# A change to a kernel

A Trainium2 kernel in raw Bass. Each change is traced through the code before it is run; then its result is given, and at the end why.

## The inputs

The reference program's inputs, by name, type and shape:

~~~text
L0_attn_resid: float32 [4, 512, 512]
L0_attn_Wq: float32 [512, 512]
L0_attn_Wk: float32 [512, 128]
L0_attn_Wv: float32 [512, 128]
L0_attn_Wo: float32 [512, 512]
L0_ffn_W_gate: float32 [1376, 512]
L0_ffn_W_up: float32 [1376, 512]
L0_ffn_W_down: float32 [512, 1376]
~~~

## The kernel

This version passes the check below. Parts that the changes do not touch are left out, as marked.

~~~python
from contextlib import ExitStack
import concourse.bass as bass
from concourse import mybir
F32 = mybir.dt.float32
F32R = mybir.dt.float32r
BF16 = mybir.dt.bfloat16
AXIS = mybir.AxisListType
ALU = mybir.AluOpType
ACT = mybir.ActivationFunctionType
P = 128
B, T, D = 4, 512, 512
NKV, GROUP, DH = 8, 4, 16
F = 1376
TT, KC = T // P, D // P
QT = D // P
KVW = NKV * DH
FT = -(-F // P)
FW = [min(P, F - P * f) for f in range(FT)]
FIRST = (D + 2 * KVW) // (2 * P)
SCALE = float(DH) ** -0.5
EPS = 1e-5
MASKED = -1.0e30
CHUNK_N = [T - P * c for c in range(TT)]
CHUNK_AT = [sum(CHUNK_N[:c]) for c in range(TT + 1)]
HEADS_OF = [2 if 2 * n <= T else 1 for n in CHUNK_N]
BANK_AT = [sum(GROUP // h for h in HEADS_OF[:i]) for i in range(TT + 1)]
BANKS_OF = BANK_AT[TT]
S_BANKS = 3
ROWS = 3 * DH
PAIR = 2 * ROWS
PAIR_M = PAIR + 2
RING = 4
DMA = 16
MAX_AFTER = 3
PV_LAG, PV_AFTER = 2, (1, 1, 1, 0)
T_AFTER = 3
PIECE_AFTER = ((0, 1, 2, 3), (2, 2, 3, 3), (0, 1, 2, 3), (2, 3, 3, 3))
STATS_SLOT, MEAN_SLOT, APPLY_SLOT = 2, 4, 5
UNIT_SLOT = {7: ("T", 0), 9: ("T", 1), 10: ("T", 2), 11: ("T", 3), 13: ("R", 0), 15: ("R", 1),
             18: ("R", 2), 21: ("V", 0), 23: ("R", 3), 26: ("R", 4)}
SUMS_SLOT, INVERSE_SLOT = 2, 8
WO_HI, WO_LO, O_LOAD, CTX_SCALE, CTX_HI, CTX_LO = 2, 4, 2, 5, 6, 7
LAST_SLOT = {9: ("W", 0), 13: ("W", 1), 17: ("W", 2), 21: ("W", 3), 25: ("T", 0), 26: ("T", 1), 27: ("T", 2),
             28: ("T", 3)}
MEAN_AFTER, NORMAL_AFTER = 2, 3
FFN_HI, FFN_LO = 12, 14
ROTATE_AFTER, HI_AFTER, LO_AFTER = 1, 3, 4
N_ROPE = 1 + QT
def unit_numbers(slots, groups):
    number, n = {}, 0
    for s in range(TT * NKV):
        if s % TT == 0 and s // TT < groups or s in slots:
            number[s] = n
            n += 1
    return number, n
UNIT_NO, UNITS = unit_numbers(UNIT_SLOT, NKV)
V_NO = UNIT_NO[[s for s, u in UNIT_SLOT.items() if u[0] == "V"][0]]
LAST_NO, _ = unit_numbers(LAST_SLOT, NKV - 1)
PRE_DENSE = KC + N_ROPE + 1
PRE_UNITS = PRE_DENSE + 1
PRE_BANKS = 1 + S_BANKS
def positive(count):
    return not isinstance(count, int) or count > 0
class Handover:
    def __init__(self, nc, ctx):
        def sb(name, shape, dt=F32):
            return ctx.enter_context(nc.sbuf_tensor(name, shape, dt))
        def sem(name):
            return ctx.enter_context(nc.semaphore(name))
        self.wo = [sb(f"wo_{p}", [P, KC, D], F32R) for p in ("hi", "lo")]
        self.w = [sb(f"w_{p}", [P, KC, D + 2 * KVW], F32R) for p in ("hi", "lo")]
        self.o_in = sb("o_in", [P, 2, QT, P])
        self.inverse = sb("inverse", [P, 2, QT, P])
        self.x_res = sb("x_res", [P, 2, D])
        self.x = sb("x_in", [P, TT, D])
        self.xn = sb("xn", [P, TT, D])
        self.xt = [sb(f"xt_{p}", [P, KC, T], F32R) for p in ("hi", "lo")]
        self.ident = sb("ident", [P, P])
        self.half = sb("half", [P, TT])
        self.eps = sb("eps", [P, TT])
        self.stats = sb("stats2", [P, 6])
        self.mean_var = sb("mean_var2", [P, 2])
        self.var_eps = sb("var_eps2", [P, 1])
        self.rstd = sb("rstd2", [P, 1])
        self.last_o_stored = sem("last_o_stored")
        self.ctx_scaled = sem("ctx_scaled")
        self.ctx_hi_ready = sem("ctx_hi_ready")
        self.ctx_lo_ready = sem("ctx_lo_ready")
        self.o_loaded = [sem(f"o_loaded{r}") for r in range(2)]
        self.xres_loaded = [sem(f"xres_loaded{r}") for r in range(2)]
        self.ln_stats = sem("ln2_stats")
        self.ln_mean = sem("ln2_mean")
        self.var_ready = sem("var2_ready")
        self.rstd_ready = sem("rstd2_ready")
def load_o(sp, d, to, b, t):
    o = d["o"][b].rearrange("g (j s w) t -> s (g j) w t", j=GROUP, s=2)[0]
    for c in range(KC):
        heads, at = slice(P // DH * c, P // DH * (c + 1)), slice(P * t, P * (t + 1))
        sp.dma_start(to.o_in[:, t % 2, c], o[heads, :, at]).then_inc(to.o_loaded[t % 2], DMA)
        sp.dma_start(to.inverse[:, t % 2, c], d["inverse"][b, heads, at].unsqueeze(1).broadcast_to(
            [P // DH, DH, P])).then_inc(to.o_loaded[t % 2], DMA)
def load_residual(sp, d, to, b, t):
    sp.dma_start(to.x_res[:, t % 2], d["x"][b, P * t:P * (t + 1)]).then_inc(to.xres_loaded[t % 2], DMA)
def scale_ctx(dve, to, b, t):
    r = t % 2
    dve.wait_ge(to.o_loaded[r], 2 * KC * DMA * (TT // 2 * b + t // 2 + 1))
    dve.tensor_tensor(to.o_in[:, r], to.o_in[:, r], to.inverse[:, r], ALU.mult).then_inc(to.ctx_scaled, 1)
def ctx_high(act, to, b, t, parts):
    act.wait_ge(to.ctx_scaled, TT * b + t + 1)
    act.copy(parts[0][:], to.o_in[:, t % 2]).then_inc(to.ctx_hi_ready, 1)
def ctx_low(dve, to, b, t, parts):
    dve.wait_ge(to.ctx_hi_ready, TT * b + t + 1)
    dve.tensor_tensor(parts[1][:], to.o_in[:, t % 2], parts[0][:].bitcast(F32), ALU.subtract
                      ).then_inc(to.ctx_lo_ready, 1)
def add_residual(dve, to, b, t, projected, x1):
    dve.wait_ge(to.xres_loaded[t % 2], DMA * (TT // 2 * b + t // 2 + 1))
    return dve.tensor_tensor(x1[:, t], projected, to.x_res[:, t % 2], ALU.add)
def tile_statistics(dve, to, t, x1):
    dve.bn_stats(to.stats[:], x1[:, t]).then_inc(to.ln_stats, 1)
def tile_mean(dve, to):
    dve.bn_aggr(to.mean_var[:], to.stats[:]).then_inc(to.ln_mean, 1)
def tile_rstd(pool, to, n):
    pool.wait_ge(to.ln_mean, n + 1)
    pool.tensor_tensor(to.var_eps[:], to.mean_var[:, 1:2], to.eps[:, 0:1], ALU.add).then_inc(to.var_ready, 1)
    pool.wait_ge(to.var_ready, n + 1)
    pool.tensor_tensor(to.rstd[:], to.var_eps[:], to.half[:, 0:1], ALU.pow).then_inc(to.rstd_ready, 1)
def tile_normalise(dve, to, b, t, x1):
    dve.wait_ge(to.rstd_ready, TT * b + t + 1)
    return dve.tensor_scalar(to.xn[:, t], x1[:, t], to.mean_var[:, 0:1], to.rstd[:, 0:1], ALU.subtract, ALU.mult)
def row_sums(d, b):
    return d["o"][b].rearrange("g (j s w) (k t) -> s w (g j) k t", j=GROUP, s=2, k=TT)[1, 0]
def row_inverses(d, b):
    return d["inverse"][b].rearrange("h (k t) -> (h k) t", k=TT)
def phase_1(nc, d, to):
    with ExitStack() as ctx:
        def sb(name, shape, dt=F32):
            return ctx.enter_context(nc.sbuf_tensor(name, shape, dt))
        def psum(name, shape):
            return ctx.enter_context(nc.psum_tensor(name, shape, F32))
        def sem(name):
            return ctx.enter_context(nc.semaphore(name))
        ident = to.ident
        ident_b = sb("ident_b", [P, P], BF16)
        mask_q = sb("mask_q", [P, 2, P], BF16)
        half, eps = to.half, to.eps
        cos = sb("cos", [P, T])
        sin = sb("sin", [P, T])
        w_hi, w_lo = to.w
        x_in, xn, (xt_hi, xt_lo) = to.x, to.xn, to.xt
        stats = sb("stats", [P, TT, 6])
        mean_var = sb("mean_var", [P, TT, 2])
        var_eps = sb("var_eps", [P, TT])
        rstd = sb("rstd", [P, TT])
        carrier = sb("carrier", [P, 2, TT])
        rot_c = sb("rot_c", [P, 2, T])
        rot_s = sb("rot_s", [P, 2, T])
        r_hi = sb("r_hi", [P, 2, T], F32R)
        r_lo = sb("r_lo", [P, 2, T], F32R)
        v_next = sb("v_next", [P, TT, KVW])
        v_ones = sb("v_ones", [P, TT, NKV, 2 * DH])
        q_rows = [sb(f"q_rows{r}", [PAIR_M, GROUP, T]) for r in range(RING)]
        k_rows = [sb(f"k_rows{r}", [PAIR_M, T]) for r in range(RING)]
        m_raw = sb("m_raw", [P, 2, TT * GROUP])
        m_parts = sb("m_parts", [P, 2, TT, 2, GROUP])
        m_t = [sb(f"m_t{r}", [2 * GROUP, T]) for r in range(2)]
        probs = sb("probs", [P, 2, GROUP, CHUNK_AT[TT]])
        o_sb = sb("o_sb", [P, 2, T])
        sums = sb("sums", [P, P])
        w_raw = probs[:].rearrange("p r j t -> p (r j t)")[:, 0:KC * (D + 2 * KVW)].rearrange("p (c n) -> p c n", c=KC)
        ps_s = psum("ps_s", [P, S_BANKS, T])
        ps_t = psum("ps_t", [P, S_BANKS, T])
        ps_o = psum("ps_o", [P, T])
        ps_d = psum("ps_d", [P, T])
        def dense_bank(unit):
            if isinstance(unit, int) and unit < PRE_DENSE and unit % PRE_BANKS:
                return ps_t[:, unit % PRE_BANKS - 1]
            return ps_d[:]
        consts_ready = sem("consts_ready")
        const_step = sem("const_step")
        rows_cleared = sem("rows_cleared")
# ... lines 181 to 201 left out
        scores_ready = sem("scores_ready")
        max_done = sem("max_done")
        m_hi_ready = sem("m_hi_ready")
        m_split = sem("m_split")
        m_staged = [sem(f"m_staged{r}") for r in range(2)]
        scores_t_ready = sem("scores_t_ready")
        exp_done = sem("exp_done")
        probs_masked = sem("probs_masked")
# ... lines 210 to 221 left out
        def o_tile(b, g):
            if isinstance(b, int) and b == B - 1 and g == NKV - 1:
                return to.o_in[:, 1].rearrange("p c t -> p (c t)")
            return o_sb[:, g % 2]
        R_STORE = 3 * DMA
        ROW_DMAS = 4 * DMA
        def first_ctx(t):
            return [part[:, t % 2].rearrange("p (c t) -> p c t", c=QT) for part in (r_hi, r_lo)]
        def w_unit(t):
            return LAST_UNIT0 + LAST_NO[[s for s, u in LAST_SLOT.items() if u == ("W", t)][0]]
        block = ctx.enter_context(nc.Block())
        @block.sync
        def _(sp):
            def load_x(b):
                for t in range(TT):
                    sp.dma_start(x_in[:, t], d["x"][b, P * t:P * (t + 1)]).then_inc(x_loaded[t], DMA)
            load_x(0)
            for at, name, width in ((0, "wq", D), (D, "wk", KVW), (D + KVW, "wv", KVW)):
                sp.dma_start(w_raw[:, :, at:at + width],
                             d[name].rearrange("(c p) n -> p c n", p=P)).then_inc(w_loaded, DMA)
            sp.dma_start(cos[:], d["cos"]).then_inc(tables_loaded, DMA)
            sp.dma_start(sin[:], d["sin"]).then_inc(tables_loaded, DMA)
            sp.dma_start(d["wo_raw"], d["wo"]).then_inc(raw_copied, DMA)
            def copy_raw(n):
                name = ("wg", "wu", "wd")[n // 4]
                rows = d[name].shape[0] // 4
                at = slice(rows * (n % 4), rows * (n % 4 + 1))
                sp.dma_start(d[name + "_raw"][at], d[name][at]).then_inc(raw_copied, DMA)
            def store_rotated(b, k):
                sp.wait_ge(r_lo_ready, N_ROPE * b + k + 1)
                to = d["k_parts"][b] if k == 0 else d["q_parts"][b, P // DH * (k - 1):P // DH * k]
                for part, tile in enumerate((r_hi, r_lo, r_hi) if k == 0 else (r_hi, r_hi, r_lo)):
                    sp.dma_start(to[:, part], tile[:, k % 2, :].bitcast(F32)).then_inc(r_stored[k], DMA)
            def stage_rows(b, g, n):
                used = BANKS_OF * (n - RING + 1)
                if not isinstance(used, int):
                    sp.compute_val(used)
                if g == 0:
                    sp.wait_ge(r_stored[0], R_STORE * (b + 1))
                if g % 2 == 0:
                    sp.wait_ge(r_stored[1 + g // 2], R_STORE * (b + 1))
                if positive(used):
                    sp.wait_ge(scores_t_ready, used)
                r = g % RING
                heads = d["q_parts"][b, GROUP * g:GROUP * (g + 1)].rearrange("(i s) p w t -> s (p w) i t", s=2)
                for s in range(2):
                    sp.dma_start(q_rows[r][ROWS * s:ROWS * (s + 1), s:GROUP:2, :], heads[s]
                                 ).then_inc(rows_staged[r], DMA)
                for s in range(2):
                    sp.dma_start(k_rows[r][ROWS * s:ROWS * (s + 1), :],
                                 d["k_parts"][b, g].rearrange("p w t -> (p w) t")).then_inc(rows_staged[r], DMA)
            def stage_max(g, unit):
                sp.wait_ge(dense_evacuated, unit + 1)
                sp.dma_start(q_rows[g % RING][PAIR:PAIR_M], m_t[g % 2][:]).then_inc(m_staged[g % 2], DMA)
            def store_o(b, g):
                sp.wait_ge(o_evacuated, NKV * b + g + 1)
                last = isinstance(b, int) and b == B - 1 and g == NKV - 1
                to_dram = d["o"][b, g] if g >= 0 else d["o"][b - 1, NKV - 1]
                sp.dma_start(to_dram, o_tile(b, g)).then_inc(to.last_o_stored if last else o_stored[g % 2], DMA)
            def load_sums(b):
                for stored in o_stored:
                    sp.wait_ge(stored, DMA * NKV // 2 * (b + 1))
                sp.dma_start(sums[:], row_sums(d, b)).then_inc(sums_loaded, DMA)
            def store_inverse(b):
                sp.wait_ge(inverse_ready, b + 1)
                sp.dma_start(row_inverses(d, b), sums[:]).then_inc(inverse_stored, DMA)
# ... lines 288 to 309 left out
            def iteration(b, has_next):
# ... lines 311 to 313 left out
                unit0 = UNITS * b + PRE_UNITS
                number = UNIT_NO if has_next else LAST_NO
                for slot in range(TT * NKV):
                    g, i = slot // TT, slot % TT
                    if i == 1 and (has_next or g < NKV - 1):
                        stage_max(g + 1, unit0 + number[slot - 1])
                    if i == 1 and (g >= 1 or positive(b)):
                        store_o(b, g - 1)
                    if has_next and UNIT_SLOT.get(slot - LO_AFTER, "-")[0] == "R":
# ... lines 323 to 325 left out
                    if i == 1 and g + 3 >= NKV and has_next:
                        stage_rows(b + 1, g + 3 - NKV, NKV * b + g + 3)
                    if not positive(b) and i >= 2 and g < 6:
                        copy_raw(2 * g + i - 2)
                    if positive(b) and slot == SUMS_SLOT:
                        load_sums(b - 1)
                    if positive(b) and slot == INVERSE_SLOT + 1:
                        store_inverse(b - 1)
                    if not has_next:
                        prepare_batch_0(slot)
                if not has_next:
                    store_o(b, NKV - 1)
            sp.wait_ge(rows_cleared, 2 * RING)
            for k in range(3):
                store_rotated(0, k)
            stage_rows(0, 0, 0)
            stage_rows(0, 1, 1)
            store_rotated(0, 3)
            stage_rows(0, 2, 2)
            store_rotated(0, 4)
            stage_max(0, PRE_UNITS - 1)
            iteration(0, True)
            with sp.Fori(1, B - 1) as b:
                iteration(b, True)
            iteration(B - 1, False)
            for r, stored in enumerate(o_stored):
                sp.wait_ge(stored, DMA * (NKV // 2 * B - r))
            for stored in r_stored:
                sp.wait_ge(stored, R_STORE * B)
            sp.wait_ge(inverse_stored, DMA * (B - 1))
        @block.gpsimd
        def _(pool):
            pool.memset(half[:], -0.5)
            pool.memset(eps[:], EPS)
            pool.memset(v_ones[:], 1.0)
            pool.memset(ident[:], 0.0)
            pool.memset(ident_b[:], 0.0)
            pool.memset(mask_q[:], 0.0).then_inc(const_step, 1)
            pool.wait_ge(const_step, 1)
            for tile in (ident, ident_b):
                nc.gpsimd.affine_select(out=tile[:], in_=tile[:], compare_op=ALU.not_equal, fill=1.0, base=0,
                                        pattern=[[-1, P]], channel_multiplier=1)
            nc.gpsimd.affine_select(out=mask_q[:], in_=mask_q[:], compare_op=ALU.is_ge, fill=MASKED, base=0,
                                    pattern=[[0, 2], [-1, P]], channel_multiplier=1).then_inc(consts_ready, 1)
            pool.wait_ge(consts_ready, 1)
            def layernorm_scale(b):
                pool.wait_ge(ln_mean, TT * (b + 1))
                nc.gpsimd.tensor_tensor(var_eps[:], mean_var[:, :, 1], eps[:], ALU.add).then_inc(var_ready, 1)
                pool.wait_ge(var_ready, b + 1)
                nc.gpsimd.tensor_tensor(rstd[:], var_eps[:], half[:], ALU.pow).then_inc(rstd_ready, 1)
            def rotate(b, k, unit):
                r = k % 2
                pool.wait_ge(dense_evacuated, unit + 1)
                nc.gpsimd.tensor_tensor(rot_s[:, r], rot_s[:, r], sin[:], ALU.mult).then_inc(rope_sin, 1)
                pool.wait_ge(rope_sin, N_ROPE * b + k + 1)
                nc.gpsimd.tensor_tensor(rot_c[:, r], rot_c[:, r], rot_s[:, r], ALU.add).then_inc(rope_done, 1)
            layernorm_scale(0)
            for r in range(RING):
                pool.memset(q_rows[r][0:PAIR], 0.0).then_inc(rows_cleared, 1)
            pool.wait_ge(tables_loaded, 2 * DMA)
            for k in range(N_ROPE):
                rotate(0, k, KC + k)
            def mask_probs(b, g, c):
                n = NKV * b + g
                pool.wait_ge(exp_done, BANKS_OF * n + BANK_AT[c + 1])
                nc.gpsimd.tensor_tensor(carrier[:, g % 2, c:c + 1], half[:, 0:1], half[:, 0:1], ALU.add)
                diagonal = probs[:, g % 2, :, CHUNK_AT[c]:CHUNK_AT[c] + P]
                nc.gpsimd.affine_select(out=diagonal, in_=diagonal, compare_op=ALU.is_ge, fill=0.0, base=0,
                                        pattern=[[0, GROUP], [1, P]], channel_multiplier=-1).then_inc(probs_masked, 1)
            def iteration(b, has_next):
                for slot in range(TT * NKV):
                    if has_next and slot == MEAN_SLOT:
                        layernorm_scale(b + 1)
                    kind, t = LAST_SLOT.get(slot - MEAN_AFTER, "--")
                    if not has_next and kind == "W":
                        tile_rstd(pool, to, t)
                    kind, k = UNIT_SLOT.get(slot - ROTATE_AFTER, "--")
                    if has_next and kind == "R":
                        rotate(b + 1, k, UNITS * b + PRE_UNITS + UNIT_NO[slot - ROTATE_AFTER])
                    mask_probs(b, slot // TT, slot % TT)
            with pool.Fori(0, B - 1) as b:
                iteration(b, True)
            iteration(B - 1, False)
        @block.scalar
        def _(act):
            def xt_high(unit, kc):
                act.wait_ge(dense_ready, unit + 1)
                nc.scalar.copy(xt_hi[:, kc], dense_bank(unit)).then_inc(xt_hi_ready, 1)
            def rotated_high(b, k):
                act.wait_ge(rope_done, N_ROPE * b + k + 1)
                if k >= 2:
                    act.wait_ge(r_stored[k - 2], R_STORE * (b + 1))
                elif not isinstance(b, int):
                    act.wait_ge(r_stored[N_ROPE - 1 - k], R_STORE * b)
                nc.scalar.copy(r_hi[:, k % 2], rot_c[:, k % 2]).then_inc(r_hi_ready, 1)
            def v_evacuate(unit):
                act.wait_ge(dense_ready, unit + 1)
                act.wait_ge(dense_evacuated, unit)
                nc.scalar.copy(v_next[:].rearrange("p t n -> p (t n)"), dense_bank(unit)).then_inc(dense_evacuated, 1)
            def v_place(b, unit):
                act.wait_ge(dense_evacuated, unit + 1)
                nc.scalar.copy(v_ones[:, :, :, 0:DH].rearrange("p t h w -> p (t h) w"),
                               v_next[:].rearrange("p t (h w) -> p (t h) w", w=DH)).then_inc(v_ready, 1)
            def max_evacuate(b, g, unit):
                act.wait_ge(dense_ready, unit + 1)
                if not isinstance(b, int) or b >= 1 or g >= 2:
                    act.wait_ge(m_staged[g % 2], DMA * (NKV // 2 * b + g // 2))
                nc.scalar.copy(m_t[g % 2][:], ps_d[0:2 * GROUP, :]).then_inc(dense_evacuated, 1)
            def exponentials(b, g, c):
                heads = HEADS_OF[c]
                for u in range(GROUP // heads):
                    n = BANKS_OF * (NKV * b + g) + BANK_AT[c] + u
                    if c == 0 and u == 0:
                        if positive(NKV * b + g - 1):
                            act.wait_ge(pv_done, NKV * b + g - 1)
                    act.wait_ge(scores_t_ready, n + 1)
                    nc.scalar.activation(
                        probs[:, g % 2, heads * u:heads * (u + 1), CHUNK_AT[c]:CHUNK_AT[c + 1]],
                        ps_t[:, (BANK_AT[c] + u) % S_BANKS, 0:heads * CHUNK_N[c]].rearrange("p (j t) -> p j t", j=heads),
                        ACT.Exp, scale=SCALE).then_inc(exp_done, 1)
            def o_evacuate(b, g):
                act.wait_ge(pv_done, NKV * b + g + 1)
                if positive(NKV // 2 * b + g // 2):
                    act.wait_ge(o_stored[g % 2], DMA * (NKV // 2 * b + g // 2))
                nc.scalar.copy(o_tile(b, g), ps_o[:]).then_inc(o_evacuated, 1)
            def first_ctx_high(t):
                if t < 2:
                    act.wait_ge(r_stored[N_ROPE - 1 - t], R_STORE * B)
                else:
                    act.wait_ge(dense_ready, w_unit(t - 2) + 1)
                ctx_high(act, to, 0, t, first_ctx(t))
            def iteration(b, has_next):
                unit0 = UNITS * b + PRE_UNITS
                slots, number = (UNIT_SLOT, UNIT_NO) if has_next else (LAST_SLOT, LAST_NO)
                for slot in range(TT * NKV):
                    g, i = slot // TT, slot % TT
# ... lines 462 to 466 left out
                    if i == 1 and (has_next or g < NKV - 1):
                        max_evacuate(b, g + 1, unit0 + number[slot - 1])
                    if i == PV_LAG - 1 and (g >= 1 or positive(b)):
                        o_evacuate(b, g - 1)
                        if g == 0:
# ... lines 472 to 496 left out
            v_evacuate(KC + N_ROPE)
            act.wait_ge(consts_ready, 1)
            v_place(0, KC + N_ROPE)
            max_evacuate(0, 0, PRE_UNITS - 1)
            iteration(0, True)
            with act.Fori(1, B - 1) as b:
                iteration(b, True)
            iteration(B - 1, False)
        @block.vector
        def _(dve):
            swap = [(p + DH // 2) % DH + DH * (p // DH) for p in range(32)]
            def layernorm_stats(b, t):
                dve.wait_ge(x_loaded[t], DMA * (b + 1))
                nc.vector.bn_stats(stats[:, t], x_in[:, t]).then_inc(ln_stats, 1)
            def layernorm_mean():
                for t in range(TT):
                    nc.vector.bn_aggr(mean_var[:, t], stats[:, t]).then_inc(ln_mean, 1)
            def layernorm_apply(b, t):
                dve.wait_ge(rstd_ready, b + 1)
                nc.vector.tensor_scalar(xn[:, t], x_in[:, t], mean_var[:, t, 0:1], rstd[:, t:t + 1],
                                        ALU.subtract, ALU.mult).then_inc(xn_ready, 1)
            def xt_low(b, kc, unit):
                dve.wait_ge(xt_hi_ready, KC * b + kc + 1)
                nc.vector.tensor_tensor(xt_lo[:, kc], dense_bank(unit), xt_hi[:, kc].bitcast(F32),
                                        ALU.subtract).then_inc(dense_evacuated, 1)
            def rope_cos(b, k, unit):
                r = k % 2
                if k >= 2:
                    dve.wait_ge(r_lo_ready, N_ROPE * b + k - 1)
                elif positive(b):
                    dve.wait_ge(r_lo_ready, N_ROPE * b)
                dve.wait_ge(dense_ready, unit + 1)
                nc.vector.tensor_tensor(rot_c[:, r], dense_bank(unit), cos[:], ALU.mult)
            def rope_swap(k, unit):
                nc.vector.stream_shuffle(rot_s[:, k % 2], dense_bank(unit), swap).then_inc(dense_evacuated, 1)
            def rotated_low(b, k):
                r = k % 2
                dve.wait_ge(r_hi_ready, N_ROPE * b + k + 1)
                nc.vector.tensor_tensor(r_lo[:, r], rot_c[:, r], r_hi[:, r].bitcast(F32),
                                        ALU.subtract).then_inc(r_lo_ready, 1)
            def row_max(n, g, i, between=()):
                heads, width = HEADS_OF[i], CHUNK_N[i]
                for u in range(GROUP // heads):
                    at = GROUP * (TT - 1 - i) + heads * u
                    dve.wait_ge(scores_ready, BANKS_OF * n + BANK_AT[i] + u + 1)
                    nc.vector.tensor_reduce(
                        out=m_raw[:, g % 2, at:at + heads], op=ALU.max, axis=AXIS.X,
                        in_=ps_s[:, (BANK_AT[i] + u) % S_BANKS, 0:heads * width].rearrange("p (j t) -> p j t", j=heads)
                    ).then_inc(max_done, 1)
                    if u < len(between):
                        between[u]()
            def split_max(n, g):
                r = g % 2
                raw = m_raw[:, r, :].rearrange("p (q j) -> p q j", j=GROUP)
                hi = m_parts[:, r, :, 0, :]
                lo = m_parts[:, r, :, 1, :]
                dve.wait_ge(max_done, BANKS_OF * (n + 1))
                nc.vector.tensor_copy(hi.bitcast(F32R), raw).then_inc(m_hi_ready, 1)
                dve.wait_ge(m_hi_ready, n + 1)
                nc.vector.tensor_tensor(lo.bitcast(F32R), raw, hi, ALU.subtract).then_inc(m_split, 1)
            def invert_sums(b):
                dve.wait_ge(sums_loaded, DMA * (b + 1))
                if positive(b):
                    dve.wait_ge(inverse_stored, DMA * b)
                nc.vector.reciprocal(sums[:], sums[:]).then_inc(inverse_ready, 1)
            def split_wo(c):
                dve.wait_ge(wo_hi_ready, c + 1)
                nc.vector.tensor_tensor(to.wo[1][:, c], to.wo[1][:, c].bitcast(F32), to.wo[0][:, c].bitcast(F32),
                                        ALU.subtract).then_inc(wo_split, 1)
            def split_ffn(c):
                dve.wait_ge(ffn_hi_ready, c + 1)
                nc.vector.tensor_tensor(w_lo[:, c], w_lo[:, c].bitcast(F32), w_hi[:, c].bitcast(F32), ALU.subtract)
            def first_residual(t):
                dve.wait_ge(dense_ready, w_unit(t) + 1)
                add_residual(dve, to, 0, t, ps_d[:], x_in).then_inc(dense_evacuated, 1)
            def first_statistics(t):
                dve.wait_ge(dense_evacuated, w_unit(t) + 1)
                tile_statistics(dve, to, t, x_in)
            def first_mean(t):
                dve.wait_ge(to.ln_stats, t + 1)
                tile_mean(dve, to)
            def first_normalise(t):
                tile_normalise(dve, to, 0, t, x_in).then_inc(xn_ready, 1)
            def next_work(b, slot, unit0):
# ... lines 581 to 592 left out
                for at, step in ((STATS_SLOT, layernorm_stats), (APPLY_SLOT, layernorm_apply)):
                    if 0 <= slot - at < TT // 2:
                        for t in range(2 * (slot - at), 2 * (slot - at) + 2):
                            work.append(lambda step=step, t=t: step(b + 1, t))
                return work
            def batch_0_work(slot):
                work = []
# ... lines 600 to 610 left out
                for after, step in ((1, first_residual), (1, first_statistics), (MEAN_AFTER, first_mean),
                                    (NORMAL_AFTER, first_normalise)):
                    kind, t = LAST_SLOT.get(slot - after, "--")
                    if kind == "W":
                        work.append(lambda step=step, t=t: step(t))
                return work
            def iteration(b, has_next):
                unit0 = UNITS * b + PRE_UNITS
                for slot in range(TT * NKV):
                    g, i = slot // TT, slot % TT
                    if has_next and slot == MEAN_SLOT:
                        dve.wait_ge(ln_stats, TT * (b + 2))
                    others = next_work(b, slot, unit0) if has_next else batch_0_work(slot)
                    if positive(b) and slot == INVERSE_SLOT:
                        others.append(lambda: invert_sums(b - 1))
                    if has_next or g < NKV - 2:
                        row_max(NKV * b + g + 2, g, i, others)
                        others = others[GROUP // HEADS_OF[i]:]
                        if i == TT - 1:
                            split_max(NKV * b + g + 2, g)
                    for work in others:
                        work()
            for r in range(RING):
                nc.vector.memset(k_rows[r][PAIR:PAIR_M], -1.0).then_inc(rows_cleared, 1)
            for t in range(TT):
                layernorm_stats(0, t)
# ... lines 637 to 647 left out
            for k in range(N_ROPE):
# ... lines 649 to 651 left out
                rope_swap(k, KC + k)
            dve.wait_ge(consts_ready, 1)
            row_max(0, 0, 0, [lambda: rotated_low(0, N_ROPE - 2), lambda: rotated_low(0, N_ROPE - 1)])
            for i in range(1, TT):
# ... lines 656 to 659 left out
            split_max(1, 1)
            iteration(0, True)
            with dve.Fori(1, B - 1) as b:
                iteration(b, True)
            iteration(B - 1, False)
        @block.tensor
        def _(pe):
            PRODUCTS = ((0, 0), (0, 1), (1, 0))
            W, X = (w_hi, w_lo), (xt_hi, xt_lo)
            def bank_free(unit, piece):
                read = unit - PRE_BANKS + 1 if isinstance(unit, int) and unit < PRE_DENSE else unit
                if piece == 0 and positive(read):
                    pe.wait_ge(dense_evacuated, read)
            def transposed_x(b, kc, unit, t):
                if t == 0:
                    pe.wait_ge(xn_ready, TT * (b + 1))
                bank_free(unit, t)
                mm = nc.tensor.transpose(dense_bank(unit)[:, P * t:P * (t + 1)], xn[:, t, P * kc:P * (kc + 1)], ident[:])
                if t == TT - 1:
                    mm.then_inc(dense_ready, 1)
            def project(k, unit, c):
                at = D if k == 0 else P * (k - 1)
                if k == 0 and c == 0:
                    pe.wait_ge(dense_evacuated, unit)
                bank_free(unit, c)
                for n, (w, x) in enumerate(PRODUCTS):
                    mm = nc.tensor.matmul(dense_bank(unit), W[w][:, c, at:at + P], X[x][:, c, :], start=(c == 0 and n == 0),
                                          stop=(c == KC - 1 and n == 2))
                if c == KC - 1:
                    mm.then_inc(dense_ready, 1)
            def project_v(unit, t):
                bank_free(unit, t)
                for c in range(KC):
                    for n, (w, x) in enumerate(PRODUCTS):
                        mm = nc.tensor.matmul(dense_bank(unit)[:, KVW * t:KVW * (t + 1)], X[x][:, c, P * t:P * (t + 1)],
                                              W[w][:, c, D + KVW:D + 2 * KVW], start=(c == 0 and n == 0),
                                              stop=(c == KC - 1 and n == 2))
                if t == TT - 1:
                    mm.then_inc(dense_ready, 1)
            def first_out(t, unit, c):
                if c == 0:
                    pe.wait_ge(to.ctx_lo_ready, t + 1)
                    pe.wait_ge(wo_split, KC)
                bank_free(unit, c)
                for n, (x, w) in enumerate(PRODUCTS):
                    mm = nc.tensor.matmul(ps_d[:], first_ctx(t)[x][:, c, :], to.wo[w][:, c, :],
                                          start=(c == 0 and n == 0), stop=(c == KC - 1 and n == 2))
                if c == KC - 1:
                    mm.then_inc(dense_ready, 1)
            def dense(b, kind, k, unit, piece):
                if kind == "T":
                    transposed_x(b, k, unit, piece)
                elif kind == "W":
                    first_out(k, unit, piece)
                elif kind == "R":
                    project(k, unit, piece)
                else:
                    project_v(unit, piece)
            def scores(b, g, i, j):
                n = NKV * b + g
                r, q = g % RING, TT - 1 - i
                heads, width = HEADS_OF[i], CHUNK_N[i]
                u, place = j // heads, j % heads
                if i == 0 and j == 0:
                    pe.wait_ge(rows_staged[r], ROW_DMAS * (NKV // RING * b + g // RING + 1))
                before = BANKS_OF * n + BANK_AT[i] + u - S_BANKS + 1
                if place == 0 and positive(before):
                    pe.wait_ge(max_done, before)
                out = ps_s[:, (BANK_AT[i] + u) % S_BANKS, width * place:width * (place + 1)]
                nc.tensor.matmul(out, q_rows[r][0:PAIR, j, P * q:P * (q + 1)].bitcast(F32R),
                                 k_rows[r][0:PAIR, 0:width].bitcast(F32R), start=(place == 0), stop=False)
                if place == heads - 1:
                    diagonal = ps_s[:, (BANK_AT[i] + u) % S_BANKS, 0:heads * width].rearrange("p (j t) -> p j t", j=heads)[:, :, P * q:width]
                    nc.tensor.matmul(diagonal, ident_b[:], mask_q[:, 0:heads, :], start=False, stop=True
                                     ).then_inc(scores_ready, 1)
            def transposed_max(n, g, unit):
                pe.wait_ge(m_split, n + 1)
                bank_free(unit, 0)
                for q in range(TT):
                    mm = nc.tensor.transpose(ps_d[0:2 * GROUP, P * q:P * (q + 1)],
                                             m_parts[:, g % 2, q].rearrange("p w j -> p (w j)"), ident[:])
                mm.then_inc(dense_ready, 1)
            def scores_t(b, g, c, j):
                n = NKV * b + g
                r = g % RING
                heads, width = HEADS_OF[c], CHUNK_N[c]
                u, place = j // heads, j % heads
                if c == 0 and j == 0:
                    pe.wait_ge(m_staged[g % 2], DMA * (NKV // 2 * b + g // 2 + 1))
                before = BANKS_OF * n + BANK_AT[c] + u - S_BANKS + 1
                if place == 0 and positive(before):
                    pe.wait_ge(exp_done, before)
                bank = ps_t[:, (BANK_AT[c] + u) % S_BANKS, 0:heads * width].rearrange("p (j t) -> p j t", j=heads)
                mm = nc.tensor.matmul(bank[:, place, :], k_rows[r][:, P * c:P * (c + 1)].bitcast(F32R),
                                      q_rows[r][:, j, P * c:T].bitcast(F32R), start=(place == 0), stop=(place == heads - 1))
                if place == heads - 1:
                    mm.then_inc(scores_t_ready, 1)
            def weighted_v(b, g, c):
                n = NKV * b + g
                pe.wait_ge(probs_masked, TT * n + c + 1)
                if c == 0:
                    if positive(n):
                        pe.wait_ge(o_evacuated, n)
                    if g == 0:
                        pe.wait_ge(v_ready, b + 1)
                for j in range(GROUP):
                    mm = nc.tensor.matmul(ps_o[32 * j:32 * j + 2 * DH, P * c:T], v_ones[:, c, g % NKV, :],
                                          probs[:, g % 2, j, CHUNK_AT[c]:CHUNK_AT[c + 1]],
                                          start=(c == 0), stop=(c == TT - 1))
                if c == TT - 1:
                    mm.then_inc(pv_done, 1)
            def iteration(b, has_next):
                unit0 = UNITS * b + PRE_UNITS
                slots, number = (UNIT_SLOT, UNIT_NO) if has_next else (LAST_SLOT, LAST_NO)
                for slot in range(TT * NKV):
                    g, i = slot // TT, slot % TT
                    kind, k = slots.get(slot, "--")
                    for j in range(GROUP):
                        if has_next or g < NKV - 2:
                            scores(b, g + 2, i, j)
                        scores_t(b, g, i, j)
                        before, c = divmod(slot - PV_LAG, TT)
                        if j == PV_AFTER[c] and (before >= 0 or positive(b)):
                            weighted_v(b, before, c)
                        if i == 0 and j == MAX_AFTER and (has_next or g < NKV - 1):
                            transposed_max(NKV * b + g + 1, g + 1, unit0 + number[slot])
                        if kind == "T" and j == T_AFTER:
                            for t in range(TT):
                                transposed_x(b + 1, k, unit0 + number[slot], t)
                        elif kind in ("R", "V", "W"):
                            for piece in range(4):
                                if PIECE_AFTER[i][piece] == j:
                                    dense(b + 1, kind, k, unit0 + number[slot], piece)
                if not has_next:
                    for c in range(TT - PV_LAG, TT):
                        weighted_v(b, NKV - 1, c)
            pe.wait_ge(consts_ready, 1)
            for unit in range(KC + N_ROPE + 1):
                kind = "T" if unit < KC else "R" if unit < KC + N_ROPE else "V"
                if unit == KC:
                    pe.wait_ge(w_split, KC)
                for piece in range(4):
                    dense(0, kind, unit - KC if kind == "R" else unit, unit, piece)
            for g in range(2):
                for i in range(TT):
                    for j in range(GROUP):
                        scores(0, g, i, j)
                    if g == 1 and i == 1:
                        transposed_max(0, 0, PRE_UNITS - 1)
            iteration(0, True)
            with pe.Fori(1, B - 1) as b:
                iteration(b, True)
            iteration(B - 1, False)
WO_SLOT = 3
def ring_units(has_next):
    units = []
    for f in range(FT):
        units += [("gate", f), ("up", f)]
        if has_next and 0 <= f - WO_SLOT < TT:
            units.append(("wo", f - WO_SLOT))
    if has_next:
        units += [("T", kc) for kc in range(KC)]
    return {u: n for n, u in enumerate(units)}
BANKS = 4
RING_FULL = ring_units(True)
RING_LAST = ring_units(False)
def phase_2(nc, d, to):
    with ExitStack() as ctx:
        def sb(name, shape, dt=F32):
            return ctx.enter_context(nc.sbuf_tensor(name, shape, dt))
        def sem(name):
            return ctx.enter_context(nc.semaphore(name))
# ... lines 832 to 839 left out
        bank = [ctx.enter_context(nc.psum_tensor(f"bank{k}", [P, T], F32)) for k in range(BANKS)]
        ps_y = ctx.enter_context(nc.psum_tensor("ps_y", [P, TT, D], F32))
# ... lines 842 to 864 left out
        def gate_weights(part, c, f):
            if f < FIRST:
                return to.w[part][:, c, P * f:P * (f + 1)]
            return wg[part][:, c, P * (f - FIRST):P * (f - FIRST) + FW[f]]
        def up_weights(part, c, f):
            if f < FIRST:
                return to.w[part][:, c, P * (FIRST + f):P * (FIRST + f + 1)]
            return wu[part][:, c, P * (f - FIRST):P * (f - FIRST) + FW[f]]
        def splits(f):
            return f + 2 * max(f - FIRST, 0)
        block = ctx.enter_context(nc.Block())
        @block.sync
        def _(sp):
            def load_next_o(b, t):
                sp.wait_ge(to.ctx_lo_ready, TT * b + t - 1)
                load_o(sp, d, to, b, t)
            def load_next_residual(b, t):
                if positive(TT * (b - 1) + t - 1):
                    sp.wait_ge(x1_ready, TT * (b - 1) + t - 1)
                load_residual(sp, d, to, b, t)
            def load_ffn(f):
                m, at = FW[f], P * (f - FIRST)
                for w, name in ((wg, "wg_raw"), (wu, "wu_raw")) if f >= FIRST else ():
                    sp.dma_start(w[1][:, :, at:at + m].bitcast(F32),
                                 d[name].rearrange("(c p) n -> p c n", p=P)[:, :, P * f:P * f + m]
                                 ).then_inc(ffn_loaded[f], DMA)
                sp.dma_start(wd[1][0:m, f].bitcast(F32), d["wd_raw"][P * f:P * f + m]).then_inc(ffn_loaded[f], DMA)
            def store_x1(b, t):
                sp.wait_ge(x1_ready, TT * (b - 1) + t + 1)
                sp.dma_start(d["x1"][b, P * t:P * (t + 1)], xn[:, t]).then_inc(x1_stored, DMA)
            def iteration(b, has_next):
                if positive(b):
                    sp.wait_ge(y_stored, TT * DMA * b)
                    sp.wait_ge(x1_stored, TT * DMA * b)
                    sp.dma_start(y[:], d["x1"][b].rearrange("(t p) n -> p t n", p=P)).then_inc(y_loaded, DMA)
                if has_next:
                    if not positive(b):
                        sp.wait_ge(inverse_stored, DMA)
                    for t in range(2):
# ... lines 904 to 930 left out
        def _(pool):
            with pool.Fori(TT, B * TT) as n:
                tile_rstd(pool, to, n)
        @block.scalar
        def _(act):
            def split_ffn_hi(f):
                act.wait_ge(ffn_loaded[f], DMA * (splits(f + 1) - splits(f)))
                m, at = FW[f], P * (f - FIRST)
                for w in (wg, wu) if f >= FIRST else ():
                    nc.scalar.copy(w[0][:, :, at:at + m], w[1][:, :, at:at + m].bitcast(F32)).then_inc(ffn_hi_ready, 1)
                nc.scalar.copy(wd[0][0:m, f], wd[1][0:m, f].bitcast(F32)).then_inc(ffn_hi_ready, 1)
            def ctx_hi(b, t):
                n = TT * (b - 1) + t
                if positive(n):
                    act.wait_ge(wo_done, n)
                ctx_high(act, to, b, t, ctx_t)
            def xt_hi(b, kc, units):
                act.wait_ge(xt_done, KC * (b - 1) + kc + 1)
                nc.scalar.copy(xt[0][:, kc], bank[units["T", kc] % BANKS][:]).then_inc(xt_hi_ready, 1)
            def iteration(b, has_next):
                units = RING_FULL if has_next else RING_LAST
                first = isinstance(b, int) and b == 0
                for f in range(FT):
                    n, m, r = FT * b + f, FW[f], f % 2
                    act.wait_ge(gate_ready, n + 1)
                    if not first or f >= 2:
                        act.wait_ge(h_lo_ready, FT * b if f < 2 else n - 1)
                    nc.scalar.activation(h[0:m, r], bank[units["gate", f] % BANKS][0:m, :], ACT.Silu
                                         ).then_inc(silu_done, 1)
                    act.wait_ge(h_ready, n + 1)
                    if not first or f >= 2:
                        act.wait_ge(down_done, FT * b if f < 2 else n - 1)
                    nc.scalar.copy(h_parts[0][0:m, r], h[0:m, r]).then_inc(h_hi_ready, 1)
                    if first and f + 2 < FT:
# ... lines 965 to 977 left out
        def _(dve):
            def split_ffn_lo(f):
                m, at = FW[f], P * (f - FIRST)
                for k, w in enumerate((wg, wu) if f >= FIRST else ()):
                    dve.wait_ge(ffn_hi_ready, splits(f) + k + 1)
                    nc.vector.tensor_tensor(w[1][:, :, at:at + m], w[1][:, :, at:at + m].bitcast(F32),
                                            w[0][:, :, at:at + m].bitcast(F32), ALU.subtract).then_inc(ffn_split, 1)
                dve.wait_ge(ffn_hi_ready, splits(f + 1))
                nc.vector.tensor_tensor(wd[1][0:m, f], wd[1][0:m, f].bitcast(F32), wd[0][0:m, f].bitcast(F32),
                                        ALU.subtract).then_inc(ffn_split, 1)
            def residual(b, t, units):
                n = TT * (b - 1) + t
                dve.wait_ge(wo_done, n + 1)
                add_residual(dve, to, b, t, bank[units["wo", t] % BANKS][:], xn).then_inc(x1_ready, 1)
                dve.wait_ge(x1_ready, n + 1)
                tile_statistics(dve, to, t, xn)
            def normalise(b, t):
                dve.wait_ge(x1_stored, DMA * (TT * (b - 1) + t + 1))
                tile_normalise(dve, to, b, t, xn).then_inc(xn_ready, 1)
            def xt_lo(b, kc, units):
                k = units["T", kc] % BANKS
                dve.wait_ge(xt_hi_ready, KC * (b - 1) + kc + 1)
                nc.vector.tensor_tensor(xt[1][:, kc], bank[k][:], xt[0][:, kc].bitcast(F32),
                                        ALU.subtract).then_inc(xt_ready, 1)
# ... lines 1002 to 1047 left out
        def _(pe):
            PRODUCTS = ((0, 0), (0, 1), (1, 0))
            def three_products(out, weights, moving, chunks):
                for c in range(chunks):
                    for n, (w, m) in enumerate(PRODUCTS):
                        mm = nc.tensor.matmul(out, weights(w, c), moving(m, c), start=(c == 0 and n == 0),
                                              stop=(c == chunks - 1 and n == 2))
                return mm
            def wait_bank(unit, units, b):
                order = list(units)
                if unit >= BANKS:
                    name, t = order[unit - BANKS]
                    wait_read(name, t, b)
                elif positive(b):
                    name, t = [u for u, q in RING_FULL.items() if q % BANKS == unit % BANKS][-1]
                    wait_read(name, t, b - 1)
            def wait_read(name, t, b):
                if name == "gate":
                    pe.wait_ge(silu_done, FT * b + t + 1)
                elif name == "up":
                    pe.wait_ge(h_ready, FT * b + t + 1)
                elif name == "wo":
                    pe.wait_ge(x1_ready, TT * b + t + 1)
                else:
                    pe.wait_ge(xt_ready, KC * b + t + 1)
            def project_out(b, t, units, at):
                unit = units["wo", t]
                pe.wait_ge(to.ctx_lo_ready, TT * b + t + 1)
                wait_bank(unit, units, at)
                three_products(bank[unit % BANKS][:], lambda w, c: ctx_t[w][:, c, :], lambda m, c: wo[m][:, c, :],
                               KC).then_inc(wo_done, 1)
            def transposed_x(b, kc, units, at):
                unit = units["T", kc]
                pe.wait_ge(xn_ready, TT * b)
                wait_bank(unit, units, at)
                for t in range(TT):
                    mm = nc.tensor.transpose(bank[unit % BANKS][:, P * t:P * (t + 1)],
                                             xn[:, t, P * kc:P * (kc + 1)], to.ident[:])
                mm.then_inc(xt_done, 1)
            def down(b, f):
                n, m, r = FT * b + f, FW[f], f % 2
                if not positive(b):
                    pe.wait_ge(ffn_split, splits(f + 1))
                pe.wait_ge(h_lo_ready, n + 1)
                if f == 0 and (not isinstance(b, int) or b > 0):
                    pe.wait_ge(y_evacuated, TT * b)
                for t in range(TT):
                    for k, (w, p) in enumerate(PRODUCTS):
                        mm = nc.tensor.matmul(ps_y[:, t], h_parts[w][0:m, r, P * t:P * (t + 1)], wd[p][0:m, f, :],
                                              start=(f == 0 and k == 0), stop=(f == FT - 1 and k == 2))
                mm.then_inc(down_done, 1)
            def iteration(b, has_next):
                units = RING_FULL if has_next else RING_LAST
# ... lines 1101 to 1124 left out
def build(nc, d):
    with ExitStack() as ctx:
        handover = Handover(nc, ctx)
        phase_1(nc, d, handover)
        phase_2(nc, d, handover)
def rope_tables():
# ... lines 1131 to 1142 left out
    heads = P // DH
    return (np.tile(np.concatenate([cos, cos]), (heads, 1)).astype(f),
            np.tile(np.concatenate([-sin, sin]), (heads, 1)).astype(f))
def kernel(L0_attn_resid, L0_attn_Wq, L0_attn_Wk, L0_attn_Wv, L0_attn_Wo, L0_ffn_W_gate, L0_ffn_W_up,
# ... lines 1147 to 1156 left out
    for name, a in given.items():
        a = np.ascontiguousarray(a)
        arrays[f"in_{name}"] = a
        d[name] = nc.dram_tensor(f"in_{name}", a.shape, F32, kind="ExternalInput").ap()
    for name, shape in (("q_parts", (B, D // DH, 3, DH, T)), ("k_parts", (B, NKV, 3, DH, T)),
                        ("o", (B, NKV, P, T)), ("inverse", (B, NKV * GROUP, T)), ("x1", (B, T, D)), ("wo_raw", (D, D)), ("wg_raw", (D, F)),
                        ("wu_raw", (D, F)), ("wd_raw", (F, D))):
        d[name] = nc.dram_tensor(f"scratch_{name}", shape, F32, kind="Internal").ap()
    d["out"] = nc.dram_tensor("out", (B, T, D), F32, kind="ExternalOutput").ap()
# ... lines 1166 to 1169 left out
~~~

## The check

Each version is built for the chip and then run in the instruction-level simulator with its race detector on. The run must end, and the outputs must be finite and agree with the reference within bounds. A version can fail by a data race, a semaphore race, a deadlock, NaN or inf, wrong values, a read of memory that it has not written, or a refusal by the build. The simulator fills memory that was never written with NaN and refuses most reads of bytes that still belong to an earlier tile.

## Change 1, to the kernel above

~~~diff
--- before.py
+++ after.py
@@ -22,7 +22,7 @@
 MASKED = -1.0e30
 CHUNK_N = [T - P * c for c in range(TT)]
 CHUNK_AT = [sum(CHUNK_N[:c]) for c in range(TT + 1)]
-HEADS_OF = [2 if 2 * n <= T else 1 for n in CHUNK_N]
+HEADS_OF = [T // n for n in CHUNK_N]
 BANK_AT = [sum(GROUP // h for h in HEADS_OF[:i]) for i in range(TT + 1)]
 BANKS_OF = BANK_AT[TT]
 S_BANKS = 3
@@ -61,6 +61,10 @@
 PRE_BANKS = 1 + S_BANKS
 def positive(count):
     return not isinstance(count, int) or count > 0
+def last_in_bank(k):
+    if k >= S_BANKS:
+        return k - S_BANKS
+    return max(n for n in range(BANKS_OF) if n % S_BANKS == k) - BANKS_OF
 class Handover:
     def __init__(self, nc, ctx):
         def sb(name, shape, dt=F32):
@@ -141,7 +145,7 @@
             return ctx.enter_context(nc.semaphore(name))
         ident = to.ident
         ident_b = sb("ident_b", [P, P], BF16)
-        mask_q = sb("mask_q", [P, 2, P], BF16)
+        mask_q = sb("mask_q", [P, GROUP, P], BF16)
         half, eps = to.half, to.eps
         cos = sb("cos", [P, T])
         sin = sb("sin", [P, T])
@@ -366,7 +370,7 @@
                 nc.gpsimd.affine_select(out=tile[:], in_=tile[:], compare_op=ALU.not_equal, fill=1.0, base=0,
                                         pattern=[[-1, P]], channel_multiplier=1)
             nc.gpsimd.affine_select(out=mask_q[:], in_=mask_q[:], compare_op=ALU.is_ge, fill=MASKED, base=0,
-                                    pattern=[[0, 2], [-1, P]], channel_multiplier=1).then_inc(consts_ready, 1)
+                                    pattern=[[0, GROUP], [-1, P]], channel_multiplier=1).then_inc(consts_ready, 1)
             pool.wait_ge(consts_ready, 1)
             def layernorm_scale(b):
                 pool.wait_ge(ln_mean, TT * (b + 1))
@@ -722,7 +726,7 @@
                 u, place = j // heads, j % heads
                 if i == 0 and j == 0:
                     pe.wait_ge(rows_staged[r], ROW_DMAS * (NKV // RING * b + g // RING + 1))
-                before = BANKS_OF * n + BANK_AT[i] + u - S_BANKS + 1
+                before = BANKS_OF * n + last_in_bank(BANK_AT[i] + u) + 1
                 if place == 0 and positive(before):
                     pe.wait_ge(max_done, before)
                 out = ps_s[:, (BANK_AT[i] + u) % S_BANKS, width * place:width * (place + 1)]
@@ -743,17 +747,17 @@
                 n = NKV * b + g
                 r = g % RING
                 heads, width = HEADS_OF[c], CHUNK_N[c]
-                u, place = j // heads, j % heads
+                if j % heads:
+                    return
+                u = j // heads
                 if c == 0 and j == 0:
                     pe.wait_ge(m_staged[g % 2], DMA * (NKV // 2 * b + g // 2 + 1))
-                before = BANKS_OF * n + BANK_AT[c] + u - S_BANKS + 1
-                if place == 0 and positive(before):
+                before = BANKS_OF * n + last_in_bank(BANK_AT[c] + u) + 1
+                if positive(before):
                     pe.wait_ge(exp_done, before)
-                bank = ps_t[:, (BANK_AT[c] + u) % S_BANKS, 0:heads * width].rearrange("p (j t) -> p j t", j=heads)
-                mm = nc.tensor.matmul(bank[:, place, :], k_rows[r][:, P * c:P * (c + 1)].bitcast(F32R),
-                                      q_rows[r][:, j, P * c:T].bitcast(F32R), start=(place == 0), stop=(place == heads - 1))
-                if place == heads - 1:
-                    mm.then_inc(scores_t_ready, 1)
+                nc.tensor.matmul(ps_t[:, (BANK_AT[c] + u) % S_BANKS, 0:heads * width], k_rows[r][:, P * c:P * (c + 1)].bitcast(F32R),
+                                 q_rows[r][:, j:j + heads, P * c:T].bitcast(F32R), start=True, stop=True
+                                 ).then_inc(scores_t_ready, 1)
             def weighted_v(b, g, c):
                 n = NKV * b + g
                 pe.wait_ge(probs_masked, TT * n + c + 1)
~~~

### Trace

1. The diff, hunk by hunk.
 - `HEADS_OF = [T // n for n in CHUNK_N]`: alters heads per PSUM bank, and through it `BANK_AT`, `BANKS_OF` and every count on `max_done`, `scores_ready`, `scores_t_ready`, `exp_done`.
 - `last_in_bank(k)`: new helper, giving the index of the previous user of a bank.
 - `mask_q`: from `[P, 2, P]` to `[P, GROUP, P]`, bf16.
 - `affine_select` on `mask_q`: pattern widened to `[0, GROUP]`.
 - `scores`: `before` for the `max_done` wait uses `last_in_bank`.
 - `scores_t`: returns unless `j % heads == 0`, waits on `exp_done` through `last_in_bank`, and issues one matmul per bank over `heads` heads into `ps_t`.

2. Constants. `CHUNK_N` is [512, 384, 256, 128]. `HEADS_OF` goes from [1, 1, 2, 2] to [1, 1, 2, 4]. `BANK_AT` goes from [0, 4, 8, 10, 12] to [0, 4, 8, 10, 11], and `BANKS_OF` from 12 to 11. Every chunk still fits: 512, 384, 2*256 = 512, 4*128 = 512 fp32, at most one 2 KiB bank. 12 was a multiple of `S_BANKS` = 3 and 11 is not, so the bank sequence now restarts at 0 after ending at 10 % 3 = 1.

3. Does the helper name the true previous user of each bank? Within a group bank 0 holds k = 0, 3, 6, 9; bank 1 holds 1, 4, 7, 10; bank 2 holds 2, 5, 8. For k >= 3 it returns k - 3. For k = 0 it returns 9 - 11 = -2, for k = 1 it returns 10 - 11 = -1, for k = 2 it returns 8 - 11 = -3. `before` in group n is therefore 11n - 1, 11n and 11n - 2. Group n - 1 index 9 is done at count 11(n-1) + 10 = 11n - 1; index 10 at 11n; index 8 at 11n - 2. All three match. For n = 0 they are -1, 0 and -2, so `positive` skips the wait, as no earlier group exists. A middle trip, n = 5, k = 4: 55 + 1 + 1 = 57, which is index 1 of group 5. Last, n = 31, k = 10: 341 + 7 + 1 = 349, index 7.

4. Do increments agree with those counts? `row_max` runs `range(GROUP // heads)`: 4, 4, 2, 1 = 11 increments per group; it waits `scores_ready` at `BANKS_OF * n + BANK_AT[i] + u + 1`, and `scores` increments once at `place == heads - 1`: 11 per group. `exponentials` also makes 11 per group, each waiting `n + 1` on `scores_t_ready`. `scores_t` increments at j = 0..3, 0..3, {0, 2}, {0}: 11. `mask_probs` waits `BANKS_OF * n + BANK_AT[c + 1]`, 11 for c = 3. `split_max` waits `BANKS_OF * (n + 1)`; `stage_rows` uses `BANKS_OF * (n - RING + 1)`. All are derived from the same table.

5. Is the four-head `scores` bank correct at i = 3? q = 0, width 128, bank (10 + 0) % 3 = 1, columns 128*place. Place 0 has `start=True`. The Trainium skill's PSUM page states that the first-matmul flag clears the written bits of the whole bank on the written quadrants, and that a later matmul without it overwrites clear columns. Places 1 to 3 write fresh columns with `start=False`, so they overwrite; the diagonal then adds where all bits are set. Its output is `[:, :, 0:128]` over 4 heads, 512 columns, and its moving operand `mask_q[:, 0:heads, :]` is 4*128. Shapes agree.

6. Who writes the two new `mask_q` slabs? `memset(mask_q[:], 0.0)` covers the whole tile, `const_step` is awaited, and the widened `affine_select` writes all four heads before `consts_ready`. `pe.wait_ge(consts_ready, 1)` precedes all TensorE work. That closes unwritten memory.

7. Does the extra 512 bytes fit? The printed handover tiles come to about 86,600 bytes per partition (wo 16,384; w 24,576; o_in, inverse, x_res 12,288; x and xn 16,384; xt 16,384; small ones). Phase 1 comes to about 119,104 with the larger mask (q_rows 32,768; probs 40,960; k_rows 8,192; others). About 205,700 against roughly 212,992 leaves 7 KiB. Lines 181 to 201 are left out; the printed neighbours there are semaphores.

8. Is the merged `scores_t` matmul equal to the old ones? Before, head `j` went to `bank[:, place, :]` at columns width*place. Now the moving operand `q_rows[r][:, j:j + heads, P * c:T]` streams head by head, width columns each, into `0:heads * width`, the same column order. For c = 2: j = 0 and 2, two runs of 256. For c = 3: four runs of 128 from column 384. The stationary `k_rows` block depends on c alone. The contraction spans 98 rows, starting at partition 0 on both. N is at most 512. `start=True, stop=True` is right for a single-matmul group.

9. Could the output's flat 2-D shape against a 3-D moving operand be refused? The diagonal matmul already passes a 3-D moving operand, and element counts match. No printed matmul mixes the two ranks, so the lines give no refusal, only some residual uncertainty.

10. Does reading later heads sooner race with staging? At c = 3, heads 1 to 3 are read at j = 0. `rows_staged` covers all four row DMAs before this group's scores, and `m_staged` is awaited at c = 0, j = 0, covering the `q_rows` tail for all heads. Reuse of the slot waits for all 11 `scores_t_ready` of the group four earlier. Closed by that count.

11. Can the new readiness order deadlock? TensorE's k = 0 of the next group needs `row_max` of k = 9 (slot i = 2); k = 1 needs k = 10, the first thing VectorE does in slot i = 3. Old k = 0 and 1 needed the same indices, and old k = 2 needed 11 where the new one needs 8. The ScalarE side is alike: the exponential of k = 10 needs only j = 0 of slot 3. In VectorE's slot 3, `others[0]` runs after the single reduce, then `split_max`, then the rest; `split_max` depends only on VectorE's own increments. So `m_split` moves earlier, if at all. `next_work`, `batch_0_work` and the ScalarE `iteration` body are partly left out, so work inside them is not judged.

12. Does `row_max` or the exponential read the right bytes at i = 3? `m_raw` at = 4*0 + 0, columns 0:4, from bank 1 as [4, 128]; `probs` takes heads 0:4 at 1152:1280. Both cover exactly what the two old halves covered. In the opening part, dense units also use `ps_t`, but `stage_max(0, PRE_UNITS - 1)` waits for all evacuations before `m_staged`, which gates `scores_t`.

13. Weighing. No fault follows from the printed lines. The riskiest new access is bank reuse across groups, now that 11 is not a multiple of 3; `max(n for n in range(BANKS_OF) if n % S_BANKS == k) - BANKS_OF` closes it with exact counts. The next risk is the mixed-rank matmul at the builder. The forecast is that the version passes.

Verdict before the run: it passes the check (chance of passing: 86 in 100).

### Result

The version passed the check.

## Why change 1 passed

A near version failed with a data race:

~~~text
PsumBankConflict: PSUM bank conflict (core 0): PE WRITE(ps_s) and the earlier DVE READ(ps_s) both use PSUM bank 0, partitions 0-31, and nothing orders them: the earlier instruction is DVE instruction #49 and engine PE is only synchronized with DVE instructions through #48.
Prior Instruction I-2335 : DVE TensorReduce wait:S[scores_ready]>=10 out=[dt.float32@m_raw_set+6:[[32, 128], [1, 2]]] in=[dt.float32@ps_s_set:[[1536, 128], [256, 2], [1, 256]]] op=AluOpType.max axis=AxisListType.X  update:S[max_done]++1
[cut]
~~~

From that version to this one:

~~~diff
--- before.py
+++ after.py
@@ -62,4 +62,8 @@
 def positive(count):
     return not isinstance(count, int) or count > 0
+def last_in_bank(k):
+    if k >= S_BANKS:
+        return k - S_BANKS
+    return max(n for n in range(BANKS_OF) if n % S_BANKS == k) - BANKS_OF
 class Handover:
     def __init__(self, nc, ctx):
@@ -723,5 +727,5 @@
                 if i == 0 and j == 0:
                     pe.wait_ge(rows_staged[r], ROW_DMAS * (NKV // RING * b + g // RING + 1))
-                before = BANKS_OF * n + BANK_AT[i] + u - S_BANKS + 1
+                before = BANKS_OF * n + last_in_bank(BANK_AT[i] + u) + 1
                 if place == 0 and positive(before):
                     pe.wait_ge(max_done, before)
@@ -749,5 +753,5 @@
                 if c == 0 and j == 0:
                     pe.wait_ge(m_staged[g % 2], DMA * (NKV // 2 * b + g // 2 + 1))
-                before = BANKS_OF * n + BANK_AT[c] + u - S_BANKS + 1
+                before = BANKS_OF * n + last_in_bank(BANK_AT[c] + u) + 1
                 if positive(before):
                     pe.wait_ge(exp_done, before)
~~~

It could most easily have broken where a PSUM bank passes from one group of scores to the next. `HEADS_OF` is now [1, 1, 2, 4], so `BANKS_OF` is 11, not a multiple of `S_BANKS` = 3, and index 0 of a group follows index 9, not index 8, in bank 0.

The near version waited for `BANKS_OF * n + BANK_AT[i] + u - S_BANKS + 1`. For n = 1, index 0, that is 9, which covers index 8. The reduce named by the message waits `S[scores_ready]>=10` and writes `m_raw_set+6`: index 9 of group 0, heads 2 and 3 at i = 2, in bank 9 % 3 = 0. PE was ordered through DVE #48 only, and the reduce is #49. The PE write is not named; it is likely group 1, index 0.

`max(n for n in range(BANKS_OF) if n % S_BANKS == k) - BANKS_OF` gives -2 there, so the new wait is 11 - 2 + 1 = 10, exactly that reduce. The formula before the change was exact because 12 is a multiple of 3.

The deciding rule is in the message, and the Trainium skill states it too: two engines must be kept in order on one bank and quadrant.

On a chip. No chip run of this version is shown, and a pass in the simulator leaves that open.

The trace in hindsight. The forecast was right. Step 3 decided it: it worked out the previous user of each bank and found waits of 11n - 1, 11n and 11n - 2, which recount correctly, and the near run shows the first is needed. The result settles step 9's doubt about the flat output against the three-dimensional moving operand: the build accepted it. It also settles step 7, whose sum recounts to 205,704 bytes but rested partly on left-out lines, and step 11, where the bodies of `next_work` and `batch_0_work` were partly unseen.

To carry over. When a change alters how many bank uses a group makes, check whether that count is still a multiple of the number of banks; if it is not, recompute for the first uses of each group which earlier use held the same bank and what count its reader reaches.
